# A change to a kernel

A Trainium2 kernel in raw Bass. Each change is traced through the code before it is run; then its result is given, and at the end why.

## The inputs

From the reference program:

~~~python
kernel_name = 'mk_lm_tower_d1_tok_ids256_r4_1cde92'
~~~

The reference program's inputs, by name, type and shape:

~~~text
x: int32 [64, 128]
L0_tok_freq_bands: float32 [32]
L0_tok_w1: float32 [64, 128]
L0_tok_b1: float32 [128]
L0_tok_gamma: float32 [128]
L0_tok_beta: float32 [128]
L0_tok_w2: float32 [128, 64]
L0_tok_b2: float32 [64]
L0_attn_in_proj_w: float32 [644, 64]
L0_attn_conv_w: float32 [384, 1, 4]
L0_attn_conv_b: float32 [384]
L0_attn_dt_bias: float32 [4]
L0_attn_A_log: float32 [4]
L0_attn_D: float32 [4]
L0_attn_norm_w: float32 [256]
L0_attn_out_proj_w: float32 [64, 256]
L0_ffn_Wg: float32 [8, 64]
L0_ffn_bg: float32 [8]
L0_ffn_W1: float32 [8, 256, 64]
L0_ffn_b1: float32 [8, 256]
L0_ffn_W2: float32 [8, 64, 256]
L0_ffn_b2: float32 [8, 64]
~~~

## The kernel

This version passes the check below. Parts that the changes do not touch are left out, as marked.

~~~python
from contextlib import ExitStack
import numpy as np
import concourse.bass as bass
from concourse import mybir
F32 = mybir.dt.float32
F16 = mybir.dt.float16
I32 = mybir.dt.int32
U32 = mybir.dt.uint32
ALU = mybir.AluOpType
ACT = mybir.ActivationFunctionType
AX = mybir.AxisListType
NSEQ, T = 64, 128
D, HID = 64, 128
NF = 32
DI, NH, HD, NS, KW = 256, 4, 64, 64, 4
NXBC = DI + 2 * NS
NIN = DI + NXBC + NH
E, EH = 8, 256
GB = 4
NG = NSEQ // GB
GT = GB * T
NK = 3 * NF + 1
PAD = 3
SW = PAD + T + 1
NQ = 2 * E
LN_EPS = 1e-5
WSCALE = 256.0
MASKED = -1e30
NCH = 4
NP = E // 2
def constants():
# ... lines 32 to 36 left out
    dft[:, 0] = np.tile(cos, (1, 3))
    dft[:, 1] = np.tile(-sin, (1, 3))
# ... lines 39 to 45 left out
    return {
# ... lines 47 to 51 left out
        "iota": np.tile(np.arange(E, dtype=np.float32), (128, 1)),
    }
def build(nc, inp, out):
    with ExitStack() as ctx:
        def sb(name, shape, dt=F32):
            return ctx.enter_context(nc.sbuf_tensor(name, shape, dt))
        def sem(name):
            return ctx.enter_context(nc.semaphore(name))
        bank = [ctx.enter_context(nc.psum_tensor(f"bank{i}", [128, 512], F32)) for i in range(8)]
# ... lines 61 to 89 left out
        bg = sb("bg", [128, E])
        ew1_hi = sb("ew1_hi", [128, E * EH], F16)
        ew1_lo = sb("ew1_lo", [128, E * EH], F16)
        eb1 = sb("eb1", [128, NQ])
        ew2 = sb("ew2", [128, NQ, D])
# ... lines 95 to 106 left out
        coef = sb("coef", [NK, NSEQ])
        h = sb("h", [128, NG, GB, 2, D])
        ut_parts = sb("ut_parts", [128, NSEQ, SW], F16)
        ut_pair = sb("ut_pair", [128, NSEQ, SW], F16)
# ... lines 111 to 125 left out
        cs_dram = nc.dram_tensor("cs_dram", [NSEQ * NH, T], F32).ap()
        csb = sb("csb", [128, GB * NH, T])
        dec = sb("dec", [128, GB, NH, T])
# ... lines 129 to 156 left out
        share_dram = nc.dram_tensor("share_dram", [E, GT], F32).ap()
# ... lines 158 to 161 left out
        res = sb("res", [128, GB, D])
        ew1 = dec[:, :, :, :].rearrange("p b h t -> p (b h t)")
        csb_flat = csb[:, :, :].rearrange("p a t -> p (a t)")
        win = csb_flat[:, 0:NIN]
# ... lines 166 to 173 left out
        mixer_loaded = sem("mixer_loaded")
        bigloaded = sem("bigloaded")
        poolset = sem("poolset")
        utset = sem("utset")
# ... lines 178 to 181 left out
        mix_weights = sem("mix_weights")
        scaled = sem("scaled")
        expert_weights = sem("expert_weights")
        spec_ps = sem("spec_ps")
        m2_ready = sem("m2_ready")
# ... lines 187 to 289 left out
        big_loads = [
# ... lines 291 to 298 left out
            (bg[:, :], inp["bg"].partition_broadcast(128)),
            (ew1[0:D, :], inp["ew1T"]), (ew1[D:128, :], inp["ew1T"]),
            (eb1[:, :], inp["eb1"].rearrange("e (j p) -> p (e j)", j=2)),
            (ew2[:, :, :], inp["ew2T"].rearrange("(q p) d -> p q d", p=128)),
            (eb2[:, :], inp["eb2"].rearrange("(p e) d -> (e d) p", e=2)),
        ]
        NIDS, NTOKEN, NMIXER, NBIG = len(ids_loads), len(token_loads), len(mixer_loads), len(big_loads)
        DVE_TURNS = [1, 3, 5, 7, 9]
        def half(q):
            return 2 * (2 * (q // 4) + q % 2) + (q % 4) // 2
        def hid_done(q, f):
            on_act = [t for t in range(NQ) if t not in DVE_TURNS]
            done, turns = (hid_dve, DVE_TURNS) if q in DVE_TURNS else (hid_act, on_act)
            return done, len(turns) * f + (turns.index(q) + 1)
        def live(g):
            return not isinstance(g, int) or 0 <= g < NG
        def at(k, n):
            return isinstance(k, int) and k == n
        def after(g, n):
            return not isinstance(g, int) or g >= n
        def stretch(eng, step, lead, unroll, end, steps, extra={}):
            def written_out(k):
                step(k, k % unroll)
                if k in extra:
                    extra[k]()
            for k in range(lead):
                written_out(k)
            with eng.Fori(0, (end - lead) // unroll) as i:
                for s in range(unroll):
                    step(i * unroll + (lead + s), (lead + s) % unroll)
            for k in range(end, steps):
                written_out(k)
        def half_cols(a):
            return slice(a * NSEQ * NH // 2, (a + 1) * NSEQ * NH // 2)
        def down_bank(k, p):
            return bank[p if p >= 2 and at(k, NG + 1) else 6 + p % 2]
        T_LEAD, T_END, T_STEPS = 6, 12, NG + 5
        L_LEAD, L_STEPS = 4, NG + 3
        @block.sync
        def _(sp_):
            for dst, src in ids_loads:
                sp_.dma_start(dst, src, allow_slow_non_contiguous=True).then_inc(ids_loaded, 16)
            for dst, src in token_loads:
                sp_.dma_start(dst, src, allow_slow_non_contiguous=True).then_inc(token_loaded, 16)
            for dst, src in mixer_loads:
                sp_.dma_start(dst, src, allow_slow_non_contiguous=True).then_inc(mixer_loaded, 16)
            sp_.wait_ge(bias_zeroed, 1)
            sp_.dma_start(bias_row[D - 1:D, :], inp["convb"].rearrange("(a c) -> a c", a=1)) \
               .then_inc(bias_loaded, 16)
            def save_sums(a):
                sp_.wait_ge(csT_ready, a + 1)
                sp_.dma_start(cs_dram[a * 128:(a + 1) * 128, :], csT[:, a, :]).then_inc(cs_saved, 16)
                sp_.wait_ge(cs_saved, 16 * (a + 1))
            save_sums(0)
            def step(k, slot):
                m, f, r = k, k - 2, k - 4
                if at(k, 3):
                    save_sums(1)
                if live(m):
                    if after(m, 1):
                        sp_.wait_ge(exponent_ready, m * GB)
                    sp_.dma_start(csb[:, :, :], cs_dram[bass.ts(m, GB * NH), :].partition_broadcast(128)) \
                       .then_inc(csb_loaded, 16)
                if live(r):
                    sp_.wait_ge(res_ready, r + 1)
                    sp_.dma_start(out[bass.ts(r, GB)].rearrange("b t d -> t b d"), res[:, :, :]) \
                       .then_inc(stored, 16)
                if live(f):
                    sp_.wait_ge(combT_ready, f + 1)
                    if after(f, 1):
                        sp_.wait_ge(share_loaded, 32 * f)
                    sp_.dma_start(share_dram, combT[:, :]).then_inc(share_saved, 16)
                    if after(f, 1):
                        sp_.wait_ge(prod_ready, NP * f)
                    sp_.wait_ge(share_saved, 16 * f + 16)
                    for e in range(2):
                        sp_.dma_start(share[e * D:(e + 1) * D, :, :],
                                      share_dram.rearrange("(p e) t -> e p t", e=2)[e].partition_broadcast(D)) \
                           .then_inc(share_loaded, 16)
            stretch(sp_, step, L_LEAD, 1, NG, L_STEPS + 1)
            sp_.wait_ge(stored, 16 * NG)
        @block.gpsimd
        def _(pool):
            pool.memset(mhalf_w[:, :], -0.5).then_inc(poolc, 1)
            pool.memset(coef[:, :], 1.0).then_inc(poolset, 1)
            pool.memset(mhalf[:, :], -0.5).then_inc(poolc, 1)
            pool.memset(wz_lo[:, :], 0.0).then_inc(poolset, 1)
            pool.memset(bias_row[:, :], 0.0).then_inc(bias_zeroed, 1)
            pool.memset(ut_parts[:, :, 0:PAD], 0.0).then_inc(utset, 1)
            pool.memset(ut_pair[:, :, 0:PAD + 1], 0.0).then_inc(utset, 1)
            pool.memset(udup[:, :, :, :, D - 1:D], 1.0).then_inc(const_rows, 1)
            pool.wait_ge(m2_ready, 1)
            pool.wait_ge(poolc, 2)
            def inverse(c):
                cols = bass.ts(c, NSEQ // NCH)
                pool.tensor_tensor(inv[:, cols], m2[:, cols], mhalf_w[:, cols], ALU.pow).then_inc(inv_ready, 1)
            inverse(0)
            def step(k, slot):
                w, f, c = k, k - 1, k - 3
                ws, fs, cs_ = slot, (slot - 1) % 2, (slot - 1) % 2
                if live(w):
                    if isinstance(w, int):
                        pool.wait_ge(coef_ready, w // (NG // NCH) + 1)
                    if after(w, 2):
                        pool.wait_ge(h_ps, w - 1)
                    pool.tensor_tensor(wsc[:, ws], w1c[:, None, :].to_broadcast([NK, GB, HID]),
                                       coef[:, bass.ts(w, GB), None].to_broadcast([NK, GB, HID]),
                                       ALU.mult).then_inc(wsc_ready, 1)
                if isinstance(k, int) and k < NCH - 1:
                    inverse(k + 1)
                if live(c):
                    pool.wait_ge(h1_ready, c + 1)
                    if after(c, 2):
                        pool.wait_ge(ssq2_ready, c - 1)
                    pool.tensor_tensor(csq[:, cs_], h[:, c, :, 1, :], h[:, c, :, 1, :], ALU.mult) \
                        .then_inc(csq_ready, 1)
                if live(f):
                    pool.wait_ge(var1_ready, f + 1)
                    if after(f, 2):
                        pool.wait_ge(hn_ready, f - 1)
                    pool.tensor_tensor(rstd1[:, fs], var1[:, fs], mhalf[:, :], ALU.pow).then_inc(rstd1_ready, 1)
                if live(c):
                    pool.wait_ge(var2_ready, c + 1)
                    if after(c, 2):
                        pool.wait_ge(u_ready, c - 1)
                    pool.tensor_tensor(rstd2[:, cs_], var2[:, cs_], mhalf[:, :], ALU.pow).then_inc(rstd2_ready, 1)
                if at(k, 3):
                    pool.wait_ge(bigloaded, 16 * NBIG)
                    pool.tensor_tensor(dskip_eye[:, :, :], ident[:, None, :].to_broadcast([128, NH, T]),
                                       dskip[:, :, None].to_broadcast([128, NH, T]), ALU.mult).then_inc(skip_ready, 1)
                    pool.memset(ones[:, :], 1.0).then_inc(poolset, 1)
                    pool.memset(euler[:, :], float(np.e)).then_inc(poolc, 1)
                    pool.wait_ge(scaled, 2)
                    pool.tensor_tensor(ew1_lo[:, :], ew1[:, :], ew1_hi[:, :], ALU.subtract) \
                        .then_inc(expert_weights, 1)
            stretch(pool, step, T_LEAD, 2, T_END, T_STEPS)
            def lstep(k, slot):
                m, o, f, r = k, k - 1, k - 2, k - 3
                def skip(b):
                    if live(m):
                        pool.wait_ge(mix_ready, GB * m + (b + 1))
                        pool.tensor_tensor(dec[:, b], dec[:, b], dskip_eye[:, :, :], ALU.add).then_inc(skip_ready, 1)
                def add_pair(p):
                    if live(f) and not at(k, NG + 1):
                        pool.wait_ge(prod_ready, NP * f + (p + 1))
                        if p > 1:
                            pool.wait_ge(acc_sum, (NP - 1) * f + (p - 1))
                        pool.tensor_tensor(prod[:, 0, :], prod[:, 0, :], prod[:, p, :], ALU.add) \
                            .then_inc(acc_sum, 1)
                if live(r) and not at(k, L_STEPS - 1):
                    pool.wait_ge(prod_ready, NP * r + NP)
                    pool.wait_ge(acc_sum, (NP - 1) * r + (NP - 2))
                    if after(r, 1):
                        pool.wait_ge(out_ps, r)
                    pool.tensor_tensor(acc[:, :], prod[:, 0, :], prod[:, NP - 1, :], ALU.add).then_inc(acc_sum, 1)
                if live(f):
                    pool.wait_ge(gap_ready, f + 1)
                    pool.tensor_tensor(egap[:, :], euler[:, :], gap[:, :], ALU.pow).then_inc(egap_ready, 1)
                if live(o):
                    pool.wait_ge(ysq_ready, o + 1)
                    if after(o, 1):
                        pool.wait_ge(yssq_ps, o)
                    pool.tensor_tensor(ysum[:, :], ysq[:, 0, :], ysq[:, 1, :], ALU.add).then_inc(ysum_ready, 1)
                if live(o):
                    pool.wait_ge(yvar_ready, o + 1)
                    pool.tensor_tensor(yrstd[:, :], yvar[:, :], mhalf[:, :], ALU.pow).then_inc(yrstd_ready, 1)
                skip(0)
                skip(1)
                skip(2)
                if live(o):
                    pool.wait_ge(h2_ready, o + 1)
                    pool.tensor_tensor(hsq2[:, :, :], h[:, o, :, 1, :], h[:, o, :, 1, :], ALU.mult) \
                        .then_inc(hsq2_ready, 1)
                skip(3)
                if live(o):
                    pool.wait_ge(var3_ready, o + 1)
                    pool.tensor_tensor(rstd3[:, :], var3[:, :], mhalf[:, :], ALU.pow).then_inc(rstd3_ready, 1)
                add_pair(1)
                add_pair(2)
            stretch(pool, lstep, L_LEAD, 1, NG, L_STEPS)
        @block.scalar
        def _(act):
            for dst, src in big_loads:
                act.dma_start(dst, src, allow_slow_non_contiguous=True).then_inc(bigloaded, 16)
            act.wait_ge(token_loaded, 16 * NTOKEN)
            def step(k, slot):
                f, b, d = k - 1, k - 2, k - 4
                fs, bs = (slot - 1) % 2, slot
                if live(f):
                    act.wait_ge(h_ps, f + 1)
                    if after(f, 2):
                        act.wait_ge(var1_ready, f - 1)
                    for j in range(GB):
                        ins = act.activation(hsq[:, fs, j, :], bank[fs][:, j * T:(j + 1) * T], ACT.Square,
                                             accum_out=ssq1[:, fs, j:j + 1])
                    ins.then_inc(ssq1_ready, 1)
                if live(b):
                    act.wait_ge(hnT_ps, b + 1)
                    if after(b, 2):
                        act.wait_ge(h1_ps, b - 1)
                    act.activation(gel[:, bs, :], bank[2 + bs][:, :], ACT.Gelu, bias=beta[:, :],
                                   scale=gamma[:, :]).then_inc(gel_ready, 1)
                if live(d):
                    act.wait_ge(uT_ps, d + 1)
                    act.wait_ge(utset, 2)
                    uT = bank[5][:, :].rearrange("p (b t) -> p b t", b=GB)
                    act.activation(ut_pair[D:128, bass.ts(d, GB), PAD + 1:PAD + T + 1], uT[D:128], ACT.Copy) \
                       .then_inc(uhi_ready, 1)
                    act.activation(ut_parts[0:D, bass.ts(d, GB), PAD:PAD + T], uT[0:D], ACT.Copy) \
                       .then_inc(uhi_ready, 1)
                if live(d):
                    act.wait_ge(uhi_ready, 2 * d + 2)
                    act.activation(ut_pair[0:D, bass.ts(d, GB), PAD:PAD + T],
                                   ut_parts[0:D, bass.ts(d, GB), PAD:PAD + T], ACT.Copy).then_inc(pair_ready, 1)
                if at(k, 2):
                    act.wait_ge(bigloaded, 16 * NBIG)
                    act.activation(ew1[:, :], ew1[:, :], ACT.Copy, scale=WSCALE).then_inc(scaled, 1)
                    act.wait_ge(scaled, 1)
                    act.activation(ew1_hi[:, :], ew1[:, :], ACT.Copy).then_inc(scaled, 1)
            def soft_exp(a):
                if a == 0:
                    act.activation(aneg[:, :], aneg[:, :], ACT.Exp).then_inc(aexp, 1)
                act.wait_ge(sp_dve, 3 * a + 1)
                act.activation(sp[1][:, half_cols(a)], sp[1][:, half_cols(a)], ACT.Exp).then_inc(sp_act, 1)
            def soft_ln(a):
                act.wait_ge(sp_dve, 3 * a + 2)
                act.activation(sp[0][:, half_cols(a)], sp[2][:, half_cols(a)], ACT.Ln).then_inc(sp_act, 1)
            stretch(act, step, T_LEAD, 2, T_END, T_STEPS, {13: lambda: soft_exp(0), 14: lambda: soft_ln(0)})
            def lstep(k, slot):
                m, o, f = k, k - 1, k - 2
                def relu(q):
                    if live(f):
                        act.wait_ge(hid_ps, NQ * f + (q + 1))
                        if q >= 4 or after(f, 1):
                            act.wait_ge(down_done, NQ * f + (q - 3))
                        act.activation(hid[:, q % 4, :], bank[4 + q % 2][:, :], ACT.Relu,
                                       bias=eb1[:, half(q):half(q) + 1]) \
                           .then_inc(hid_act, 1)
                def silu_x(i):
                    if i == 0 and after(m, 2):
                        act.wait_ge(y_ps, 2 * m - 2)
                    act.wait_ge(x_ps, 2 * m + (i + 1))
                    act.activation(xs[:, slot, 2 * i:2 * i + 2].rearrange("p b h d -> p (b h d)"), bank[2 * i][:, :],
                                   ACT.Silu, scale=1.0 / WSCALE).then_inc(xs_ready, 1)
                def silu_z(i):
                    act.wait_ge(z_ps, 2 * m + (i + 1))
                    if i == 0 and after(m, 1):
                        act.wait_ge(yg_ready, 2 * m)
                    act.activation(zs[:, i, :], bank[3 - i][:, :], ACT.Silu, scale=1.0 / WSCALE) \
                       .then_inc(zs_ready, 1)
                def decay(b):
                    if live(m):
                        act.wait_ge(exponent_ready, GB * m + (b + 1))
                        act.activation(dec[:, b], dec[:, b], ACT.Exp).then_inc(decay_ready, 1)
                if live(m):
                    silu_x(0)
                if live(m):
                    silu_z(0)
                    silu_x(1)
                if live(o):
                    act.wait_ge(yg_ready, 2 * o + 2)
                    if after(o, 1):
                        act.wait_ge(ysum_ready, o)
                    act.activation(ysq[:, :, :], yg[:, :, :], ACT.Square).then_inc(ysq_ready, 1)
                relu(0)
                if live(m):
                    act.wait_ge(bc_ps, m + 1)
                    if after(m, 1):
                        act.wait_ge(g_ps, m)
                    act.activation(bT[:, :], bank[0][0:NS, :], ACT.Silu,
                                   scale=1.0 / WSCALE).then_inc(bc_ready, 1)
                    act.activation(cT[:, :], bank[0][NS:128, :], ACT.Silu,
                                   scale=1.0 / WSCALE).then_inc(bc_ready, 1)
                relu(2)
                if live(f):
                    act.wait_ge(combT_ps, f + 1)
                    if after(f, 1):
                        act.wait_ge(share_saved, 16 * f)
                    act.activation(combT[:, :], bank[1][0:E, :], ACT.Copy).then_inc(combT_ready, 1)
                relu(4)
                if live(m):
                    silu_z(1)
                relu(6)
                for b in range(GB):
                    decay(b)
                if at(k, 0):
                    soft_exp(1)
                    soft_ln(1)
                relu(8)
                relu(10)
                relu(11)
                relu(12)
                relu(13)
                relu(14)
                relu(15)
            stretch(act, lstep, L_LEAD, 2, NG, L_STEPS)
        @block.vector
        def _(dve):
            count = [0]
            def link(ins):
                count[0] += 1
                ins.then_inc(dvec, 1)
                dve.wait_ge(dvec, count[0])
            dve.wait_ge(ids_loaded, 16 * NIDS)
            dve.tensor_copy(idsf[:, :], ids[:, :]).then_inc(ids_ready, 1)
            link(dve.tensor_reduce(rowsum[0:NK, 0:1], w1x[:, :], AX.X, ALU.add))
# ... lines 605 to 616 left out
            def coefficients(c):
                cols = bass.ts(c, NSEQ // NCH)
                dve.wait_ge(inv_ready, c + 1)
                link(dve.tensor_tensor(im2[0:NF, cols], m2[0:NF, cols], zero[0:NF, cols], ALU.subtract))
                link(dve.scalar_tensor_tensor(coef[0:NF, cols], im2[0:NF, cols], freq[:, :], inv[0:NF, cols],
                                              ALU.mult, ALU.mult))
                link(dve.tensor_tensor(coef[NF:2 * NF, cols], im[NF:2 * NF, cols], inv[NF:2 * NF, cols], ALU.mult))
                link(dve.tensor_tensor(re[2 * NF:, cols], re[2 * NF:, cols], inv[2 * NF:, cols], ALU.mult))
                dve.tensor_tensor(coef[2 * NF:3 * NF, cols], re[2 * NF:, cols], zero[2 * NF:, cols], ALU.add) \
                   .then_inc(coef_ready, 1)
# ... lines 627 to 634 left out
            def input_weights():
                dve.wait_ge(mixer_loaded, 16 * NMIXER)
                link(dve.tensor_tensor(win[:, :], win[:, :], wlast[:, :], ALU.subtract))
                link(dve.tensor_scalar(win[:, :], win[:, :], WSCALE, None, ALU.mult))
                dve.wait_ge(poolset, 2)
                for d0, s0, n in ((0, 0, DI), (DI, DI + NXBC, NH)):
                    link(dve.tensor_copy(wz_hi[:, d0:d0 + n], win[:, s0:s0 + n]))
                    link(dve.tensor_tensor(wz_lo[0:D, d0:d0 + n], win[0:D, s0:s0 + n], wz_hi[0:D, d0:d0 + n],
                                           ALU.subtract))
                dve.sem_inc(dt_weights, 1)
            def conv_weights(j):
                tap = taps[:, KW - 1 - j, :]
                link(dve.tensor_tensor(tap, win[:, DI:DI + NXBC], tap, ALU.mult))
                if j == 0:
                    dve.wait_ge(bias_loaded, 16)
                    link(dve.scalar_tensor_tensor(tap, bias_row[:, :], WSCALE, tap, ALU.mult, ALU.add))
                link(dve.tensor_copy(wc_hi[:, j, :], tap))
                rows = slice(0, D) if j % 2 == 0 else slice(D, 128)
                link(dve.tensor_tensor(wc_lo[rows, j // 2, :], tap[rows], wc_hi[rows, j, :], ALU.subtract))
                dve.sem_inc(mix_weights, 1)
            def late_weights():
                dve.wait_ge(bigloaded, 16 * NBIG)
                for a in range(2):
                    link(dve.tensor_scalar(wo[:, a, 0, :], wo[:, a, 0, :], normw[:, a:a + 1], None, ALU.mult))
                    link(dve.tensor_reduce(rowsum[:, 0:1], wo[:, a, 0, :], AX.X, ALU.add))
                    link(dve.tensor_scalar(rowsum[:, 1:2], rowsum[:, 0:1], -1.0 / D, None, ALU.mult))
                    link(dve.tensor_scalar(wo[:, a, 1, :], wo[:, a, 0, :], rowsum[:, 1:2], None, ALU.add))
                link(dve.tensor_scalar(wg[:, :], wg[:, :], WSCALE, None, ALU.mult))
                link(dve.tensor_copy(wg_hi[:, :], wg[:, :]))
                link(dve.tensor_tensor(wg_lo[:, :], wg[:, :], wg_hi[:, :], ALU.subtract))
                link(dve.tensor_scalar(eb1[:, :], eb1[:, :], WSCALE, None, ALU.mult))
                link(dve.tensor_scalar(ew2[:, :, :], ew2[:, :, :], 1.0 / WSCALE, None, ALU.mult))
                dve.sem_inc(expert_weights, 1)
            def step(k, slot):
                f, b, c, d, e = k - 1, k - 2, k - 3, k - 4, k - 5
                fs, bs, cs_, ds_ = (slot - 1) % 2, slot, (slot - 1) % 2, slot
                if live(b):
                    dve.wait_ge(rstd1_ready, b + 1)
                    if after(b, 2):
                        dve.wait_ge(hnT_ps, b - 1)
                    dve.tensor_tensor(hn[:, bs], bank[bs][:, :].rearrange("p (b c) -> p b c", b=GB),
                                      rstd1[:, bs, :, None].to_broadcast([128, GB, HID]),
                                      ALU.mult).then_inc(hn_ready, 1)
                if live(c):
                    dve.wait_ge(h1_ps, c + 1)
                    dve.tensor_tensor(h[:, c], bank[4][:, :].rearrange("p (b i d) -> p b i d", b=GB, i=2),
                                      b2x[:, None, :, :].to_broadcast([128, GB, 2, D]), ALU.add) \
                       .then_inc(h1_ready, 1)
                if live(d):
                    dve.wait_ge(rstd2_ready, d + 1)
                    if after(d, 2):
                        dve.wait_ge(uT_ps, d - 1)
                    dve.tensor_tensor(udup[:, ds_, :, :, 0:D - 1],
                                      h[:, d, :, 1, None, 0:D - 1].to_broadcast([128, GB, 2, D - 1]),
                                      rstd2[:, ds_, :, None, None].to_broadcast([128, GB, 2, D - 1]),
                                      ALU.mult).then_inc(u_ready, 1)
                if live(f):
                    dve.wait_ge(ssq1_ready, f + 1)
                    dve.tensor_scalar(var1[:, fs], ssq1[:, fs], 1.0 / HID, LN_EPS, ALU.mult, ALU.add) \
                       .then_inc(var1_ready, 1)
                if live(c):
                    dve.wait_ge(csq_ready, c + 1)
                    dve.tensor_reduce(ssq2[:, cs_], csq[:, cs_], AX.X, ALU.add).then_inc(ssq2_ready, 1)
                    dve.wait_ge(ssq2_ready, c + 1)
                    dve.tensor_scalar(var2[:, cs_], ssq2[:, cs_], 1.0 / D, LN_EPS, ALU.mult, ALU.add) \
                       .then_inc(var2_ready, 1)
                if live(e):
                    dve.wait_ge(dt_ps, e + 1)
                    dve.tensor_scalar(dt[:, bass.ts(e, GB * NH)], bank[6][:, 0:GB * NH], 1.0 / WSCALE, None,
                                      ALU.mult).then_inc(dt_copied, 1)
                if live(d):
                    uT = bank[5][:, :].rearrange("p (b t) -> p b t", b=GB)
                    dve.wait_ge(uhi_ready, 2 * d + 1)
                    dve.tensor_tensor(ut_parts[D:128, bass.ts(d, GB), PAD:PAD + T], uT[D:128],
                                      ut_pair[D:128, bass.ts(d, GB), PAD + 1:PAD + T + 1], ALU.subtract) \
                       .then_inc(ulo_ready, 1)
                if isinstance(k, int) and k < NCH - 1:
                    coefficients(k + 1)
                if at(k, 1):
                    input_weights()
                if isinstance(k, int) and 2 <= k < 2 + KW:
                    conv_weights(k - 2)
            def soft_start(a):
                dve.wait_ge(dt_copied, NG // 2 * (a + 1))
                v = dt[:, half_cols(a)].rearrange("p (b h) -> p b h", h=NH)
                link(dve.tensor_tensor(v, v, dtbias[:, None, :].to_broadcast([128, NSEQ // 2, NH]), ALU.add))
                dve.scalar_tensor_tensor(sp[1][:, half_cols(a)], dt[:, half_cols(a)], -1.0, dt[:, half_cols(a)],
                                         ALU.mult, ALU.min).then_inc(sp_dve, 1)
            def soft_middle(a):
                dve.wait_ge(sp_act, 2 * a + 1)
                dve.tensor_scalar(sp[2][:, half_cols(a)], sp[1][:, half_cols(a)], 1.0, None, ALU.add) \
                   .then_inc(sp_dve, 1)
                if a == 0:
                    dve.wait_ge(aexp, 1)
                    link(dve.tensor_scalar(aneg[:, :], aneg[:, :], -1.0, None, ALU.mult))
            def soft_end(a):
                dve.wait_ge(sp_act, 2 * a + 2)
                lnw, e_, w = (t[:, half_cols(a)] for t in sp)
                one = csT[:, a, :]
                link(dve.tensor_scalar(one, w, 1.0, None, ALU.is_equal))
                link(dve.tensor_tensor(lnw, lnw, one, ALU.add))
                link(dve.tensor_tensor(lnw, lnw, e_, ALU.mult))
                link(dve.scalar_tensor_tensor(w, w, -1.0, one, ALU.add, ALU.add))
                link(dve.reciprocal(e_, w))
            def soft_last(a):
                lnw, e_, w = (t[:, half_cols(a)] for t in sp)
                link(dve.tensor_tensor(lnw, lnw, e_, ALU.mult))
                link(dve.scalar_tensor_tensor(dt[:, half_cols(a)], dt[:, half_cols(a)], 0.0, lnw, ALU.max, ALU.add))
                link(dve.tensor_tensor(e_.rearrange("p (b h) -> p b h", h=NH),
                                       dt[:, half_cols(a)].rearrange("p (b h) -> p b h", h=NH),
                                       aneg[:, None, :].to_broadcast([128, NSEQ // 2, NH]), ALU.mult))
                dve.sem_inc(sp_dve, 1)
            def take_sums(a):
                dve.wait_ge(cs_ps, a + 1)
                dve.tensor_copy(cs[:, half_cols(a)], bank[7][:, 0:128]).then_inc(cs_ready, 1)
            def take_transposed(a):
                dve.wait_ge(csT_ps, a + 1)
                dve.tensor_copy(csT[:, a, :], bank[7][:, 128:256]).then_inc(csT_ready, 1)
            stretch(dve, step, T_LEAD, 2, T_END, T_STEPS,
                    {12: lambda: soft_start(0), 14: lambda: soft_middle(0), 15: lambda: soft_end(0),
                     16: lambda: soft_last(0), 17: lambda: take_sums(0), 18: lambda: take_transposed(0)})
            soft_start(1)
            late_weights()
            def lstep(k, slot):
                m, o, f, r = k, k - 1, k - 2, k - 3
                def relu(q):
                    if live(f):
                        dve.wait_ge(hid_ps, NQ * f + (q + 1))
                        if q >= 4 or after(f, 1):
                            dve.wait_ge(down_done, NQ * f + (q - 3))
                        dve.tensor_scalar(hid[:, q % 4, :], bank[4 + q % 2][:, :], eb1[:, half(q):half(q) + 1], 0.0,
                                          ALU.add, ALU.max).then_inc(hid_dve, 1)
                def weigh(p, f):
                    if live(f):
                        dve.wait_ge(down_done, NQ * f + (4 * p + 4))
                        if p == 0 and after(f, 1):
                            dve.wait_ge(acc_sum, (NP - 1) * f)
                        dve.wait_ge(share_loaded, 32 * f + 32)
                        dve.scalar_tensor_tensor(prod[:, p, :], down_bank(f + 2, p)[:, :], eb2[:, p:p + 1],
                                                 share[:, p, :], ALU.add, ALU.mult).then_inc(prod_ready, 1)
                def exponents(b):
                    if live(m):
                        if b == 0:
                            dve.wait_ge(csb_loaded, 16 * m + 16)
                            if after(m, 1):
                                dve.wait_ge(y_ps, 2 * m)
                        for i in range(NH):
                            col = (b * NH + i)
                            ins = dve.scalar_tensor_tensor(dec[:, b, i, :], csb[:, col, :],
                                                           cs[:, bass.ds(m * (GB * NH) + col, 1)], mask[:, :],
                                                           ALU.subtract, ALU.min)
                        ins.then_inc(exponent_ready, 1)
                def mix(b):
                    if live(m):
                        if b == 0:
                            dve.wait_ge(g_ps, m + 1)
                        dve.wait_ge(decay_ready, GB * m + (b + 1))
                        for i in range(NH):
                            ins = dve.scalar_tensor_tensor(dec[:, b, i, :], dec[:, b, i, :],
                                                           dt[:, bass.ds(m * (GB * NH) + (b * NH + i), 1)],
                                                           bank[1][:, b * T:(b + 1) * T], ALU.mult, ALU.mult)
                        ins.then_inc(mix_ready, 1)
                def gate_y(i):
                    if live(m):
                        dve.wait_ge(y_ps, 2 * m + (i + 1))
                        dve.wait_ge(zs_ready, 2 * m + 2)
                        if i == 0 and after(m, 1):
                            dve.wait_ge(o_ps, m)
                        dve.tensor_tensor(yg[:, i, :], bank[2 + i][:, :], zs[:, i, :], ALU.mult) \
                           .then_inc(yg_ready, 1)
                if live(f):
                    dve.wait_ge(u2T_ps, f + 1)
                    if after(f, 1):
                        dve.wait_ge(hid_ps, NQ * f)
                    dve.tensor_copy(u2T[:, :], bank[1][:, :]).then_inc(u2hi_ready, 1)
                    dve.wait_ge(u2hi_ready, f + 1)
                    dve.tensor_tensor(u2T[D:128, :], bank[1][D:128, :], u2T[D:128, :], ALU.subtract) \
                       .then_inc(u2lo_ready, 1)
                weigh(3, r)
                if live(f):
                    dve.wait_ge(s_ps, f + 1)
                    dve.scalar_tensor_tensor(score[:, :, :], bank[1][:, 0:GB * E].rearrange("p (b e) -> p b e", b=GB),
                                             1.0 / WSCALE, bg[:, None, :].to_broadcast([128, GB, E]),
                                             ALU.mult, ALU.add).then_inc(gate, 1)
                    dve.wait_ge(gate, 7 * f + 1)
                exponents(0)
                if live(f):
                    for b in range(GB):
                        ins = dve.max(top[:, b, :], score[:, b, :])
                    ins.then_inc(gate, 1)
                    dve.wait_ge(gate, 7 * f + 2)
                    if after(f, 1):
                        dve.wait_ge(egap_ready, f)
                    dve.tensor_tensor(gap[:, :], top[:, :, 1], top[:, :, 0], ALU.subtract).then_inc(gap_ready, 1)
                    for b in range(GB):
                        ins = dve.max_index(topi[:, b, :], top[:, b, :], score[:, b, :])
                    ins.then_inc(gate, 1)
                relu(1)
                if live(f):
                    dve.wait_ge(gate, 7 * f + 3)
                    dve.tensor_copy(topf[:, :, :], topi[:, :, 0:2]).then_inc(gate, 1)
                    dve.wait_ge(egap_ready, f + 1)
                    dve.tensor_scalar(gsum[:, :], egap[:, :], 1.0, None, ALU.add).then_inc(gate_sum, 1)
                    dve.wait_ge(gate_sum, 2 * f + 1)
                    dve.reciprocal(prob[:, 0, :], gsum[:, :]).then_inc(gate_sum, 1)
                    dve.wait_ge(gate_sum, 2 * f + 2)
                    dve.tensor_tensor(prob[:, 1, :], egap[:, :], prob[:, 0, :], ALU.mult).then_inc(gate, 1)
                    dve.wait_ge(gate, 7 * f + 4)
                    for i in range(2):
                        ins = dve.tensor_tensor(pick[:, i], iota[:, None, :].to_broadcast([128, GB, E]),
                                                topf[:, :, i, None].to_broadcast([128, GB, E]), ALU.is_equal)
                    ins.then_inc(gate, 1)
                    dve.wait_ge(gate, 7 * f + 6)
                    ins = dve.tensor_tensor(pick[:, :], pick[:, :],
                                            prob[:, :, :, None].to_broadcast([128, 2, GB, E]), ALU.mult)
                    ins.then_inc(gate_mul, 1)
                    dve.wait_ge(gate_mul, f + 1)
                    if after(f, 1):
                        dve.wait_ge(combT_ps, f)
                    dve.tensor_tensor(comb[:, :, :], pick[:, 0], pick[:, 1], ALU.add).then_inc(gate, 1)
                if at(k, 2):
                    take_sums(1)
                relu(3)
                if at(k, 2):
                    take_transposed(1)
                relu(5)
                exponents(1)
                relu(7)
                exponents(2)
                exponents(3)
                if at(k, 1):
                    soft_end(1)
                    soft_last(1)
# ... lines 868 to 884 left out
                mix(3)
                if at(k, 0):
                    soft_middle(1)
                weigh(1, f)
# ... lines 889 to 909 left out
                gate_y(1)
            stretch(dve, lstep, L_LEAD, 1, NG, L_STEPS)
        @block.tensor
        def _(pe):
# ... lines 914 to 919 left out
            def step(k, slot):
# ... lines 921 to 929 left out
                if live(c):
                    if at(c, 0):
                        pe.wait_ge(tok_weights, 1)
                    pe.wait_ge(gel_ready, c + 1)
# ... lines 934 to 946 left out
                if live(e):
                    if at(e, 0):
                        pe.wait_ge(dt_weights, 1)
                    pe.wait_ge(ulo_ready, e + 1)
# ... lines 951 to 958 left out
                if live(d):
                    if at(d, 0):
                        pe.wait_ge(const_rows, 1)
                    pe.wait_ge(u_ready, d + 1)
# ... lines 963 to 969 left out
            def running_sums(a):
                pe.wait_ge(sp_dve, 3 * a + 3)
                if a == 1:
                    pe.wait_ge(csT_ready, 1)
                pe.matmul(bank[7][:, 0:128], upto[:, :], sp[1][:, half_cols(a)], start=True, stop=True) \
                  .then_inc(cs_ps, 1)
            def turn_sums(a):
                pe.wait_ge(cs_ready, a + 1)
                pe.transpose(bank[7][:, 128:256], cs[:, half_cols(a)], ident[:, :]).then_inc(csT_ps, 1)
            stretch(pe, step, T_LEAD, 2, T_END, T_STEPS, {17: lambda: running_sums(0), 18: lambda: turn_sums(0)})
            pe.wait_ge(mix_weights, KW)
            pe.wait_ge(pair_ready, NG)
            conv_parts = [(ut_parts, PAD - j, wc_hi[:, j, :]) for j in range(KW)] + \
                         [(ut_pair, PAD - 2 * j, wc_lo[:, j, :]) for j in range(KW // 2)]
            def lstep(k, slot):
# ... lines 985 to 1000 left out
                def project_z(i):
                    if i == 0 and live(o):
                        pe.wait_ge(yg_ready, 2 * o + 2)
                    if i == 1:
                        pe.wait_ge(xs_ready, 2 * m + 2)
                    for n, w_ in enumerate((wz_hi, wz_lo)):
                        ins = pe.matmul(bank[3 - i][:, :], w_[:, i * 128:(i + 1) * 128],
                                        ut_parts[:, bass.ts(m, GB), PAD:PAD + T], start=(n == 0), stop=(n == 1))
                    ins.then_inc(z_ps, 1)
                def project_bc():
                    pe.wait_ge(xs_ready, 2 * m + 1)
                    for n, (u, c0, w_) in enumerate(conv_parts):
                        ins = pe.matmul(bank[0][:, :], w_[:, DI:NXBC], u[:, bass.ts(m, GB), c0:c0 + T],
                                        start=(n == 0), stop=(n == len(conv_parts) - 1))
                    ins.then_inc(bc_ps, 1)
                def up(q):
                    if q == 0:
                        pe.wait_ge(u2lo_ready, f + 1)
                    if q >= 2:
                        pe.wait_ge(*hid_done(q - 2, f))
                    elif after(f, 1):
                        pe.wait_ge(*hid_done(NQ + q - 2, f - 1))
                    for n, w_ in enumerate((ew1_hi, ew1_lo)):
                        ins = pe.matmul(bank[4 + q % 2][:, :], w_[:, half(q) * 128:(half(q) + 1) * 128], u2T[:, :],
                                        start=(n == 0), stop=(n == 1))
                    ins.then_inc(hid_ps, 1)
                def down(q):
                    p, e, j = q // 4, q % 2, (q % 4) // 2
                    pe.wait_ge(*hid_done(q, f))
                    if q % 4 == 0 and p >= 2 and at(k, NG + 1):
                        pe.wait_ge(yvar_ready, NG)
                    elif q % 4 == 0 and (p >= 2 or after(f, 1)):
                        pe.wait_ge(prod_ready, NP * f + (p - 1))
                    if q == 4 and at(k, 2):
                        pe.wait_ge(csT_ready, 2)
                    pe.matmul(down_bank(k, p)[e * D:(e + 1) * D, :], ew2[:, half(q), :], hid[:, q % 4, :],
                              start=(j == 0), stop=(j == 1)).then_inc(down_done, 1)
# ... lines 1038 to 1048 left out
                if live(f):
                    if at(k, 2):
                        pe.wait_ge(expert_weights, 2)
                    pe.wait_ge(u2lo_ready, f + 1)
                    for j in range(GB):
# ... lines 1054 to 1059 left out
                for n in range(NQ // 2):
                    if live(f):
                        up(2 * n)
                        up(2 * n + 1)
                        if n:
                            down(2 * n - 2)
                            down(2 * n - 1)
                    if n == 0 and at(k, 2):
                        running_sums(1)
                    if n == 0 and live(m):
                        project_bc()
                    if n == 1 and at(k, 2):
                        turn_sums(1)
                    if n == 1 and live(f):
# ... lines 1074 to 1109 left out
                    if n == 6 and live(r):
                        if at(k, L_STEPS - 1):
                            parts = [prod[:, p, :] for p in range(NP)]
                            pe.wait_ge(prod_ready, NP * NG)
                        else:
                            parts = [acc[:, :]]
# ... lines 1116 to 1128 left out
                if live(m):
# ... lines 1130 to 1132 left out
                    for i in range(2):
# ... lines 1134 to 1140 left out
                        ins.then_inc(y_ps, 1)
            stretch(pe, lstep, L_LEAD, 2, NG, L_STEPS)
CONSTS = constants()
def kernel(**a):
    from concourse import bacc
    from concourse.bass_utils import run_bass_kernel_spmd
    def lay(x):
        return np.ascontiguousarray(np.asarray(x))
# ... lines 1149 to 1165 left out
    inp = {n: nc.dram_tensor(f"in_{n}", list(x.shape), mybir.dt.from_np(x.dtype), kind="ExternalInput").ap()
           for n, x in arrays.items()}
    out = nc.dram_tensor("out_tower", [NSEQ, T, D], F32, kind="ExternalOutput").ap()
# ... lines 1169 to 1172 left out
~~~

## The check

Each version is built for the chip and then run in the instruction-level simulator with its race detector on. The run must end, and the outputs must be finite and agree with the reference within bounds. A version can fail by a data race, a semaphore race, a deadlock, NaN or inf, wrong values, a read of memory that it has not written, or a refusal by the build. The simulator fills memory that was never written with NaN and refuses most reads of bytes that still belong to an earlier tile.

## Change 1, to the kernel above

~~~diff
--- before.py
+++ after.py
@@ -422,16 +422,16 @@
                     if after(c, 2):
                         pool.wait_ge(u_ready, c - 1)
                     pool.tensor_tensor(rstd2[:, cs_], var2[:, cs_], mhalf[:, :], ALU.pow).then_inc(rstd2_ready, 1)
-                if at(k, 3):
+                if at(k, NG):
                     pool.wait_ge(bigloaded, 16 * NBIG)
                     pool.tensor_tensor(dskip_eye[:, :, :], ident[:, None, :].to_broadcast([128, NH, T]),
                                        dskip[:, :, None].to_broadcast([128, NH, T]), ALU.mult).then_inc(skip_ready, 1)
                     pool.memset(ones[:, :], 1.0).then_inc(poolset, 1)
                     pool.memset(euler[:, :], float(np.e)).then_inc(poolc, 1)
-                    pool.wait_ge(scaled, 2)
-                    pool.tensor_tensor(ew1_lo[:, :], ew1[:, :], ew1_hi[:, :], ALU.subtract) \
-                        .then_inc(expert_weights, 1)
             stretch(pool, step, T_LEAD, 2, T_END, T_STEPS)
+            pool.wait_ge(scaled, 2)
+            pool.tensor_tensor(ew1_lo[:, :], ew1[:, :], ew1_hi[:, :], ALU.subtract) \
+                .then_inc(expert_weights, 1)
             def lstep(k, slot):
                 m, o, f, r = k, k - 1, k - 2, k - 3
                 def skip(b):
@@ -510,13 +510,15 @@
                     act.wait_ge(uhi_ready, 2 * d + 2)
                     act.activation(ut_pair[0:D, bass.ts(d, GB), PAD:PAD + T],
                                    ut_parts[0:D, bass.ts(d, GB), PAD:PAD + T], ACT.Copy).then_inc(pair_ready, 1)
-                if at(k, 2):
+                if at(k, NG + 1):
                     act.wait_ge(bigloaded, 16 * NBIG)
                     act.activation(ew1[:, :], ew1[:, :], ACT.Copy, scale=WSCALE).then_inc(scaled, 1)
+                if at(k, NG + 2):
                     act.wait_ge(scaled, 1)
                     act.activation(ew1_hi[:, :], ew1[:, :], ACT.Copy).then_inc(scaled, 1)
             def soft_exp(a):
                 if a == 0:
+                    act.wait_ge(bigloaded, 16 * NBIG)
                     act.activation(aneg[:, :], aneg[:, :], ACT.Exp).then_inc(aexp, 1)
                 act.wait_ge(sp_dve, 3 * a + 1)
                 act.activation(sp[1][:, half_cols(a)], sp[1][:, half_cols(a)], ACT.Exp).then_inc(sp_act, 1)
@@ -716,6 +718,8 @@
                     conv_weights(k - 2)
             def soft_start(a):
                 dve.wait_ge(dt_copied, NG // 2 * (a + 1))
+                if a == 0:
+                    dve.wait_ge(bigloaded, 16 * NBIG)
                 v = dt[:, half_cols(a)].rearrange("p (b h) -> p b h", h=NH)
                 link(dve.tensor_tensor(v, v, dtbias[:, None, :].to_broadcast([128, NSEQ // 2, NH]), ALU.add))
                 dve.scalar_tensor_tensor(sp[1][:, half_cols(a)], dt[:, half_cols(a)], -1.0, dt[:, half_cols(a)],
@@ -776,6 +780,8 @@
                     if live(m):
                         if b == 0:
                             dve.wait_ge(csb_loaded, 16 * m + 16)
+                            if at(k, 0):
+                                dve.wait_ge(expert_weights, 2)
                             if after(m, 1):
                                 dve.wait_ge(y_ps, 2 * m)
                         for i in range(NH):
~~~

### Trace

1. The hunks, in the diff's order.
- Pool T-phase: the block writing `dskip_eye`, `ones` and `euler` moves from k=3 to k=NG. `ew1_lo` with its `scaled` wait and `expert_weights` increment moves behind the stretch.
- Scalar: the `ew1` scaling moves from k=2 to k=NG+1, and the `ew1_hi` copy to k=NG+2.
- `soft_exp(0)` gains a `bigloaded` wait.
- `soft_start(0)` gains a `bigloaded` wait on Vector.
- `exponents(0)` gains `expert_weights >= 2` at k=0.

2. Do the new trip numbers exist as Python integers? NG = 64/4 = 16, T_LEAD = 6, T_END = 12, T_STEPS = 21. `stretch` writes out k=0..5, puts 6..11 in the hardware loop (three trips of two), then writes out 12..20. So 16, 17 and 18 are each emitted once and `at` sees an integer. For the last part, L_LEAD = 4, so lstep k=0 is written out too and `at(k, 0)` fires once. No block is lost and none is repeated in the loop.

3. Pool block at k=16. `bigloaded` at 16*NBIG is the full sum of the Scalar-issued DMAs, so `dskip` has landed. Counters: `poolset` gets 2 from `coef` and `wz_lo`; `ones` makes 3. The printed wait `dve.wait_ge(poolset, 2)` in `input_weights` runs at step 1 and must be met by the first two. It is, since both memsets are at Pool's start. `poolc` is 2 before `inverse(0)` and `euler` is the third; the wait for 2 never needed it. The first `skip_ready` increment comes from `dskip_eye`, still ahead of every `skip(b)`. The PE waits on `skip_ready` and the PE read of `ones` are in left-out lines; the order of increments that those waits see is unchanged.

4. Can Pool read `euler` or `dskip_eye` before its own write has finished? The Trainium skill (GPSIMD engine reference) warns that consecutive Pool instructions are no barrier between Q7 cores, so a chain through a semaphore is wanted. At k=17, c=14: Pool issues `csq` with `csq_ready` going to 15, Vector waits for 15, computes `var2`, and Pool waits `var2_ready` 15. That round trip, repeated at k=18 for 16, follows the k=16 block; each core takes its instructions in order, so completion of `csq` on all cores covers the earlier writes. `egap` reads `euler` at lstep k=2 and `skip(0)` reads `dskip_eye` after `mix_ready` 1, both later.

5. Scalar at k=17 and 18. At k=17 f=16 is dead, b=15 and d=13 are live; the scaling in place on `ew1` follows `wait_ge(bigloaded, ...)`, so both DMA halves of `ew1` have landed. `scaled` becomes 1. At k=18, `act.wait_ge(scaled, 1)` precedes the read into `ew1_hi`, which closes the read-after-write on one engine. `scaled` becomes 2. Pool waits for 2, reached only after both. The two increments are chained by that wait, so no other mix can meet it.

6. What lost its `bigloaded` cover on Scalar between k=2 and k=17? The extra after step 13 is `soft_exp(0)`, reading `aneg`. The added wait stands directly before it. `gamma` and `beta` stand behind `token_loaded` at the start. `eb1` is first read in `relu` at lstep k=2, after `hid_ps`, and PE has waited `expert_weights` 2 there.

7. What lost it on Vector? Before, `dtbias` in `soft_start(0)` after step 12 could lean on other engines' waits; now it has its own. `mask`, `bg`, `normw`, `wo`, `wg` and `ew2` come after `soft_start(0)` or `late_weights`, which waits again. On PE, `running_sums(0)` after step 17 uses `upto`, behind `sp_dve` 3, which Vector increments after that new wait. `ident` is read by Pool behind 16*NBIG; its load list is left out.

8. The shared bytes: `ew1` is the whole of `dec`, [128, 4*4*128] = 2048 fp32 = E*EH. Its life now runs to the end of Pool's T-phase. Can `exponents(0)` at k=0 overwrite it early? `expert_weights` has two increments: Vector's own in `late_weights`, already before lstep, and Pool's on `ew1_lo`. Two therefore needs Pool's subtract finished, which waited `scaled` 2, hence both Scalar reads too. `exponents(1..3)` follow on Vector; `decay` waits `exponent_ready`; `skip` waits `mix_ready`. The only printed writers of `dec` are all behind it.

9. Could another view share `dec` during steps 4 to 18? Lines 166 to 173 are left out. `sp`, `cs`, `csT` and `dt` are still live while `dec` holds decays in lstep (`soft_end(1)` runs at k=1), so they cannot lie there. `taps` and `wlast` are used in steps 1 to 5, overlapping the old life of `ew1` too. Later writes of `ew1_hi` and `ew1_lo` only shorten those tensors' lives at the front. Nothing printed collides.

10. Is there a cycle? Vector at lstep k=0 waits on Pool's `ew1_lo`. Pool reaches it after step 20; its last T waits are `h1_ready` 16 and `var2_ready` 16 at k=18, supplied by Vector steps 18. `scaled` 2 comes from Scalar step 18, which needs `uT_ps` 15 and `uhi_ready` 30. Scalar's extras: `soft_exp(0)` after 13 needs `sp_dve` 1 from Vector after 12, and `soft_ln(0)` after 14 needs `sp_dve` 2 from `soft_middle(0)` after Vector step 14, which needs Scalar's `sp_act` 1 and `uhi_ready` 21, the first of Scalar's two at its step 14. All precede step 17. Scalar's wait in `soft_exp(1)` is in lstep k=0, behind step 18, and Vector does `soft_start(1)` before blocking. No edge runs back from `expert_weights` to its producers.

11. PE consumer: at lstep k=2, `pe.wait_ge(expert_weights, 2)` stands before the loop that calls `up`, so `ew1_hi` and `ew1_lo` are complete when loaded. Arithmetic is the same: scale, fp16 part, residue. Operands remain SBUF tensors in the same dtypes on the same engines, so nothing new is asked of the build.

12. Weighing. The riskiest new access is Vector's first write to `dec` against the now late reads of `ew1`; `dve.wait_ge(expert_weights, 2)` orders it. The removed early `bigloaded` waits are replaced for `aneg` and `dtbias`. The remaining doubt is in unseen alias and PE lines. The forecast is a pass.

Verdict before the run: it passes the check (chance of passing: 88 in 100).

### Result

The version passed the check.

## Why change 1 passed

A near version failed with a data race:

~~~text
RaceCondition: Single-core race (core 0)
WRITE(dec) without proper synchronization with prior op READ(dec) which is Pool instruction #85, but this WRITE is only synchronized with Pool instructions through #84.
Prior Instruction I-371 :  PL TensorTensor wait:S[scaled]>=2 out=[dt.float16@ew1_lo_set:[[2048, 128], [1, 2048]]] in=[dt.float32@dec_set:[[2048, 128], [1, 2048]], dt.float16@ew1_hi_set:[[2048, 128], [1, 2048]]] op=AluOpType.subtract  update:S[expert_weights]++1
[cut]
~~~

From that version to this one:

~~~diff
--- before.py
+++ after.py
@@ -782,5 +782,5 @@
                             dve.wait_ge(csb_loaded, 16 * m + 16)
                             if at(k, 0):
-                                dve.wait_ge(expert_weights, 1)
+                                dve.wait_ge(expert_weights, 2)
                             if after(m, 1):
                                 dve.wait_ge(y_ps, 2 * m)
~~~

The change lets `ew1`, a view of all of `dec`, live until the end of Pool's T-phase. It could most easily have broken where Vector's `exponents(0)` starts writing `dec`.

The code settles it. `expert_weights` has two increments: `dve.sem_inc(expert_weights, 1)` in `late_weights()`, and Pool's, attached to the `ew1_lo` subtract. Vector runs `late_weights()` before lstep, so a count of 1 can be its own increment alone. `dve.wait_ge(expert_weights, 2)` is met only once the subtract has finished reading `ew1`. That subtract waited for `scaled` 2, so Scalar's scaling and its `ew1_hi` copy are done too.

The near version differs in that one number. With 1, its message names Pool's I-371, the subtract reading `dec_set`, as the prior read, and says the write of `dec` is ordered only through Pool #84. The part of the message shown does not print the writer; it is likely Vector's `scalar_tensor_tensor` in `exponents(0)`. #84 is likely the last `rstd2`, which Vector has waited for.

In the kernel before the change the subtract stood at k=3, ahead of Pool work that Vector's later T steps waited for, for example `rstd2_ready`. Moving it behind the stretch removed that cover, and the new wait replaces it.

The trace in hindsight. The forecast was right. Step 8 decided it: two increments, one of them Vector's own, so 2 needs Pool's subtract.

Step 8 has one false sentence, "The only printed writers of `dec` are all behind it": the `big_loads` DMAs into `ew1` and Scalar's in-place scaling write the same bytes before that wait. They are ordered ahead by `bigloaded` and `scaled`, so the conclusion stands. The counts in steps 2 to 5 and 10 agree with the code, but step 10's "its last T waits" leaves out Pool's `ssq2_ready` 14 and `u_ready` 14 at k=18, the latter being the last in order; Vector supplies them at its steps 16 and 17, so no cycle arises.

Steps 3, 6, 7 and 9 leaned on left-out lines: PE's waits, the load lists with `gamma`, `beta` and `ident`, and the other views. The pass settles those doubts for the simulator's run only; nothing was run on a chip.

To carry over. When a late reader of a buffer's old view is moved past the waits that used to cover it, count which increments can meet the new wait: if the writing engine itself supplies one, the threshold must also require the reader's.
